# A change to a kernel

A Trainium2 kernel in raw Bass. Each change is traced through the code before it is run; then its result is given, and at the end why.

## The inputs

The reference program's inputs, by name, type and shape:

~~~text
r_dense_x: float32 [2048, 128]
ids: int32 [2048, 26]
tbl_0: float32 [1250, 128]
tbl_1: float32 [125000, 128]
tbl_2: float32 [1000, 128]
tbl_3: float32 [1000, 128]
tbl_4: float32 [12500, 128]
tbl_5: float32 [1250, 128]
tbl_6: float32 [12500, 128]
tbl_7: float32 [12500, 128]
tbl_8: float32 [1250, 128]
tbl_9: float32 [1250, 128]
tbl_10: float32 [12500, 128]
tbl_11: float32 [12500, 128]
tbl_12: float32 [1250, 128]
tbl_13: float32 [12500, 128]
tbl_14: float32 [1000, 128]
tbl_15: float32 [1000, 128]
tbl_16: float32 [12500, 128]
tbl_17: float32 [1000, 128]
tbl_18: float32 [12500, 128]
tbl_19: float32 [1250, 128]
tbl_20: float32 [1250, 128]
tbl_21: float32 [1250, 128]
tbl_22: float32 [1000, 128]
tbl_23: float32 [1000, 128]
tbl_24: float32 [1250, 128]
tbl_25: float32 [1000, 128]
W_top1: float32 [479, 512]
b_top1: float32 [512]
W_top2: float32 [512, 256]
b_top2: float32 [256]
W_top3: float32 [256, 1]
~~~

## The kernel

This version passes the check below.

~~~python
from contextlib import ExitStack
import numpy as np
import concourse.bass as bass
from concourse import mybir
F32 = mybir.dt.float32
F32R = mybir.dt.float32r
I32 = mybir.dt.int32
ALU = mybir.AluOpType
ACT = mybir.ActivationFunctionType
P = 128
D = 128
TABLES = 26
F = TABLES + 1
HID1, HID2 = 512, 256
HALF = 2 * P
TILES, HALVES = 16, 8
VROWS, SPRAYED = 125, 112
CHUNKS = [8] * 8
KEPT = len(CHUNKS)
CHUNK_AT = [sum(CHUNKS[:n]) for n in range(KEPT + 1)]
UNIT = 2
UNITS = CHUNK_AT[KEPT] // UNIT
HOTS = 10
IDS = 3
PAIRS = (KEPT + 1) // 2
PAIR = [range(2 * p, min(2 * p + 2, KEPT)) for p in range(PAIRS)]
WHOLE_FIRST = 4
SPLIT_AT = {n: i for i, n in enumerate([*range(WHOLE_FIRST, KEPT), *range(WHOLE_FIRST)])}
SIZES = sorted(set(CHUNKS))
ROW_NO_AT = {n: sum(SIZES[:i]) for i, n in enumerate(SIZES)}
GATHERED = TABLES - KEPT
GROUPS = [range(f, min(f + 4, GATHERED)) for f in range(0, GATHERED, 4)]
TURNS = len(GROUPS)
ROWS = GATHERED + 12
FEATS = 2
FOUR = 4 * F
BATCH = 8
BATCHES = 4
GROUPED = P // 4
FROM_ROW = (0, 0, 0, 64)
PLACE = (0, 1, 2, 0)
PLACES = 3
WIDTH = 3
RECTS = [(3, 5), (6, 8), (9, 11), (12, 14), (15, 18), (18, 20), (21, 24), (24, 26), (1, 2)]
RECT_AT = [sum(x[1] for x in RECTS[:n]) for n in range(len(RECTS))]
ZP_CHUNKS = 4
PACK = 16 * 4 * len(RECTS)
PACKS = [(i, j) for i in range(len(RECTS)) for j in range(4)]
LAST_BY_SP, LAST_BY_ACT, LAST_BY_POOL = PACKS[:17], PACKS[17:30], PACKS[30:]
OUTS = 7
def feat_turns():
    order = [("ids", 0, n) for n in range(PAIRS)]
    for n in range(PAIRS):
        order += [("pair", 0, n), ("tile", 0, n)]
    order += [("tile", 0, PAIRS), ("ids", 1, 0), ("ids", 1, 1)]
    for t in range(1, TILES):
        h = t // 2
        if t % 2 == 0:
            order += [("tile", t, 0), ("pair", h, 2), ("tile", t, 1), ("ids", h + 1, 0), ("ids", h + 1, 1),
                      ("pair", h, 3), ("tile", t, 2), ("tile", t, 3), ("tile", t, 4)]
        elif h + 1 < HALVES:
            order += [("tile", t, 0), ("tile", t, 1), ("ids", h + 1, 2), ("pair", h + 1, 0), ("tile", t, 2),
                      ("ids", h + 1, 3), ("pair", h + 1, 1), ("tile", t, 3), ("tile", t, 4)]
        else:
            order += [("tile", t, n) for n in range(TURNS)]
    return {x: n for n, x in enumerate(x for x in order if x[0] == "tile" or x[1] < HALVES)}
FEAT_AT = feat_turns()
def units_before(h, n):
    return UNITS * h + CHUNK_AT[n] // UNIT
def row_at(t, f):
    return (GATHERED * t + f) % ROWS
def turns_before(t, f):
    x = GATHERED * t + f - ROWS
    return 0 if x < 0 else TURNS * (x // GATHERED) + x % GATHERED // 4 + 1
def bass_dlrm_tower(nc, dense_t, ids_gathered, ids_kept, gathered, kept, w1, b1, w2, b2, w3, out):
    with ExitStack() as ctx:
        def sb(name, shape, dt=F32):
            return ctx.enter_context(nc.sbuf_tensor(name, shape, dt))
        def lo(name, shape):
            at = (nc.sbuf_base + 31) // 32 * 32
            part = ctx.enter_context(nc.sbuf_tensor(name, shape, F32R, align_bytes=32))
            return part, nc.alloc_sbuf_tensor_at(f"{name}_before", shape, F32, offset=at)
        def pb(name, shape):
            return ctx.enter_context(nc.psum_tensor(name, shape, F32))
        def sem(name):
            return ctx.enter_context(nc.semaphore(name))
        ident, ident_r = sb("ident", [P, P]), sb("ident_r", [P, PAIRS], F32R)
        row_int, row_no = sb("row_int", [P, sum(SIZES)], I32), sb("row_no", [P, sum(SIZES)])
        table_hi = sb("table_hi", [VROWS, CHUNK_AT[KEPT], D], F32R)
        table_lo, table = lo("table_lo", [VROWS, CHUNK_AT[KEPT], D])
        ids_now = sb("ids_now", [P, TILES, GATHERED], I32)
        rows = sb("rows", [P, ROWS, D])
        at = (nc.sbuf_base + 31) // 32 * 32
        ids_few_no = ctx.enter_context(nc.sbuf_tensor("ids_few_no", [P, 2, HALF], F32R, align_bytes=32))
        ids_few = nc.alloc_sbuf_tensor_at("ids_few", [PAIRS, 2, HALF], I32, offset=at)
        ids_all = sb("ids_all", [P, IDS, 2, HALF])
        hot = sb("hot", [P, HOTS, UNIT, HALF], F32R)
        dense = sb("dense", [P, HALF])
        feat = [sb(f"feat{i}", [P, P * F]) for i in range(FEATS)]
        stage = sb("stage", [P, KEPT, P])
        z = sb("z", [P, 2 * PLACES, TABLES, GROUPED])
        zp_hi = sb("zp_hi", [P, 8, ZP_CHUNKS, GROUPED], F32R)
        zp_lo, zp = zip(*[lo(f"zp_lo{i}", [P, 8, ZP_CHUNKS, GROUPED]) for i in range(2)])
        w1_hi = sb("w1_hi", [P, ZP_CHUNKS, HID1], F32R)
        w1_lo, w1_sb = lo("w1_lo", [P, ZP_CHUNKS, HID1])
        w2_hi = sb("w2_hi", [P, HID1 // P, HID2], F32R)
        w2_lo, w2_sb = lo("w2_lo", [P, HID1 // P, HID2])
        w3_sb = sb("w3_sb", [P, HID2 // P])
        b1_sb = sb("b1_sb", [P, HID1 // P])
        b2_sb = sb("b2_sb", [P, HID2 // P])
        hid1_hi = sb("hid1_hi", [P, HID1 // P, HALF], F32R)
        hid1_lo, hid1 = lo("hid1_lo", [P, HID1 // P, HALF])
        hid2 = sb("hid2", [P, HID2 // P, HALF])
        y = hid2[0:1, 0, :]
        ps_feat = [pb(f"ps_feat{i}", [P, 512]) for i in range(2)]
        ps_gram = [pb(f"ps_gram{i}", [P, BATCH, P]) for i in range(2)]
        ps_mlp = [pb(f"ps_mlp{i}", [P, 512]) for i in range(2)]
        constants_set = sem("constants_set")
        ident_ready = sem("ident_ready")
        row_no_ready = sem("row_no_ready")
        weights_landed = sem("weights_landed")
        biases_landed = sem("biases_landed")
        weights_hi, weights_split = sem("weights_hi"), sem("weights_split")
        table_landed = [sem(f"table_landed{n}") for n in range(KEPT)]
        hi_ready, lo_ready = sem("hi_ready"), sem("lo_ready")
        ids_landed = sem("ids_landed")
        rows_landed = [[sem(f"rows_landed{i}_{n}") for n in range(TURNS)] for i in range(2)]
        ids_few_landed, ids_few_ready = sem("ids_few_landed"), sem("ids_few_ready")
        ids_spread = sem("ids_spread")
        dense_landed, dense_put = sem("dense_landed"), sem("dense_put")
        hot_built, hot_free = sem("hot_built"), sem("hot_free")
        turned, emptied = sem("turned"), sem("emptied")
        unstaged = sem("unstaged")
        gram_done = sem("gram_done")
        z_by_act, z_by_dve = sem("z_by_act"), sem("z_by_dve")
        packed = [sem(f"packed{i}") for i in range(2)]
        packed_by_pool = sem("packed_by_pool")
        packed_dense = [sem(f"packed_dense{i}") for i in range(2)]
        zp_hi_ready, zp_lo_ready = sem("zp_hi_ready"), sem("zp_lo_ready")
        hid1_hi_ready, hid1_lo_ready = sem("hid1_hi_ready"), sem("hid1_lo_ready")
        mlp_done, mlp_copied = sem("mlp_done"), sem("mlp_copied")
        y_written = sem("y_written")
        last_gram = ps_gram[0][:].rearrange("p (i a) b -> p i (a b)", i=2)
        block = ctx.enter_context(nc.Block())
        def mlp_bank(at):
            n = at - OUTS * (HALVES - 1)
            return ps_feat[n] if n in (0, 1) else last_gram[:, n - 2, :] if n in (2, 3) else ps_mlp[at % 2]
        def feature(t, first, stop):
            return feat[t % FEATS][:].rearrange("d (c j f) -> d f j c", j=4, f=F)[:, first:stop, :, :]
        def by_group(x):
            return x.rearrange("d f (j c) -> d f j c", j=4)
        def load_table(eng, n):
            x = kept[n].rearrange("(p c) d -> p (c d)", c=CHUNKS[n])
            for rows_of in (slice(0, SPRAYED), slice(SPRAYED, VROWS)):
                eng.dma_start(table[rows_of, CHUNK_AT[n]:CHUNK_AT[n + 1], :].rearrange("p c d -> p (c d)"),
                              x[rows_of, :]).then_inc(table_landed[n], 16)
        def pack_rects(eng, t, rects, done=None):
            h = t // 2
            eng.wait_ge(z_by_dve, BATCHES // 2 * (t + 1) + (t == TILES - 1))
            eng.wait_ge(z_by_act, BATCHES // 2 * (t + 1))
            for i, j in rects:
                (g, height), at = RECTS[i], RECT_AT[i]
                eng.dma_start(zp[h % 2][at:at + height, 4 * (t % 2) + j, 0:WIDTH, :],
                              z[F * j:F * j + height, PLACES * (t % 2) + PLACE[j], g - 1:g - 1 + WIDTH, :]
                              ).then_inc(done or packed[t % 2], 16)
        @block.sync
        def _(sp):
            def load_ids(h):
                if h > 0:
                    sp.wait_ge(ids_spread, PAIRS * h)
                else:
                    sp.wait_ge(constants_set, 2)
                sp.dma_start(ids_few[:], ids_kept[:, h * HALF:(h + 1) * HALF].rearrange("(p k) s -> p k s", k=2)
                             ).then_inc(ids_few_landed, 16)
            def load_dense(h):
                if h > 0:
                    sp.wait_ge(dense_put, 2 * h)
                sp.dma_start(dense[:], dense_t[:, h * HALF:(h + 1) * HALF]).then_inc(dense_landed, 16)
            def pack(t):
                h = t // 2
                if t % 2 == 0:
                    if h >= 2:
                        sp.wait_ge(mlp_done, OUTS * (h - 2) + HID1 // P)
                    sp.dma_start(zp[h % 2][:, :, ZP_CHUNKS - 1, :], dense_t[:, h * HALF:(h + 1) * HALF].rearrange(
                        "d (j c) -> d j c", c=GROUPED)).then_inc(packed_dense[h % 2], 16)
                pack_rects(sp, t, PACKS if t < TILES - 1 else LAST_BY_SP)
            load_ids(0)
            for n in range(KEPT):
                load_table(sp, n)
            load_dense(0)
            load_ids(1)
            sp.dma_start(w1_sb[:], w1).then_inc(weights_landed, 16)
            sp.dma_start(w2_sb[:], w2.rearrange("(k p) m -> p k m", p=P)).then_inc(weights_landed, 16)
            sp.dma_start(w3_sb[:], w3).then_inc(biases_landed, 16)
            sp.dma_start(b1_sb[:], b1).then_inc(biases_landed, 16)
            sp.dma_start(b2_sb[:], b2).then_inc(biases_landed, 16)
            load_dense(1)
            for t in range(2, TILES + 2):
                h = t // 2
                more = h + 1 < HALVES
                if t % 2 == 0 and more:
                    load_ids(h + 1)
                pack(t - 2)
                if t % 2 == 1 and more:
                    load_dense(h + 1)
        @block.gpsimd
        def _(pool):
            for n in SIZES:
                nc.gpsimd.iota(row_int[:, ROW_NO_AT[n]:ROW_NO_AT[n] + n], [[1, n]], base=0, channel_multiplier=n
                               ).then_inc(row_no_ready, 1)
            pool.wait_ge(constants_set, 1)
            nc.gpsimd.affine_select(out=ident[:], in_=ident[:], compare_op=ALU.not_equal, fill=1.0, base=0,
                                    pattern=[[-1, P]], channel_multiplier=1).then_inc(ident_ready, 1)
            pool.wait_ge(ids_landed, 16)
            for t in range(TILES):
                for n, group in enumerate(GROUPS):
                    if turns_before(t, group.stop - 1) > 0:
                        pool.wait_ge(turned, turns_before(t, group.stop - 1))
                    for f in group:
                        nc.gpsimd.indirect_dma_start(
                            rows[:, row_at(t, f), :], None, gathered[f],
                            bass.IndirectOffsetOnAxis(ap=ids_now[:, t, f:f + 1], axis=0),
                        ).then_inc(rows_landed[t % 2][n], 16)
            pack_rects(pool, TILES - 1, LAST_BY_POOL, packed_by_pool)
        @block.tensor
        def _(pe):
            def bank_free(at):
                if at >= 2:
                    pe.wait_ge(emptied, at - 1)
            def turn(t, n):
                at = FEAT_AT["tile", t, n]
                pe.wait_ge(rows_landed[t % 2][n], 16 * len(GROUPS[n]) * (t // 2 + 1))
                bank_free(at)
                for k, f in enumerate(GROUPS[n]):
                    mm = nc.tensor.transpose(ps_feat[at % 2][:, k * P:(k + 1) * P], rows[:, row_at(t, f), :], ident[:])
                mm.then_inc(turned, 1)
            def spread_ids(h, p):
                if h >= HALVES:
                    return
                at = FEAT_AT["ids", h, p]
                if p == 0:
                    pe.wait_ge(ids_few_ready, h + 1)
                bank_free(at)
                nc.tensor.matmul(ps_feat[at % 2][:], ident_r[:, p:p + 1].broadcast_to([P, P]),
                                 ids_few_no[:].rearrange("p k s -> p (k s)"), start=True, stop=True).then_inc(ids_spread, 1)
            def look_up(h, p):
                if h >= HALVES:
                    return
                at = FEAT_AT["pair", h, p]
                bank_free(at)
                for k, n in enumerate(PAIR[p]):
                    result = ps_feat[at % 2][:, k * HALF:(k + 1) * HALF]
                    whole = h == 0 and n < WHOLE_FIRST
                    if whole:
                        pe.wait_ge(table_landed[n], 16 * 2)
                    elif h <= 1:
                        pe.wait_ge(lo_ready, SPLIT_AT[n] + 1)
                    for i in range(CHUNKS[n] // UNIT):
                        u = units_before(h, n) + i
                        pe.wait_ge(hot_built, u + 1)
                        for c in range(UNIT):
                            ch = UNIT * i + c
                            first, last = ch == 0, ch == CHUNKS[n] - 1
                            columns = hot[0:VROWS, u % HOTS, c, :]
                            if whole:
                                mm = nc.tensor.matmul(result, table[:, CHUNK_AT[n] + ch, :], columns.bitcast(F32),
                                                      start=first, stop=last)
                            else:
                                nc.tensor.matmul(result, table_hi[:, CHUNK_AT[n] + ch, :], columns,
                                                 start=first, stop=False)
                                mm = nc.tensor.matmul(result, table_lo[:, CHUNK_AT[n] + ch, :], columns,
                                                      start=False, stop=last)
                        mm.then_inc(hot_free, 1)
            def products(t, b):
                x = feat[t % FEATS]
                if b == 0:
                    pe.wait_ge(emptied, max(FEAT_AT["tile", t, TURNS - 1], FEAT_AT["pair", t // 2, PAIRS - 1]) + 1)
                    pe.wait_ge(dense_put, t + 1)
                    if t % 2 == 1:
                        pe.wait_ge(unstaged, t // 2 + 1)
                at = BATCHES * t + b
                if at >= 2:
                    pe.wait_ge([z_by_dve, z_by_act][at % 2], at // 2)
                for c in range(BATCH):
                    four = x[:, FOUR * (BATCH * b + c):FOUR * (BATCH * b + c + 1)]
                    mm = nc.tensor.matmul(ps_gram[at % 2][0:FOUR, c, 0:FOUR], four, four, start=True, stop=True)
                mm.then_inc(gram_done, 1)
            def chunk(x, c):
                return x[:, :, c, :] if len(x.shape) == 4 else x[:, c, :]
            def split_matmuls(at, w_hi, w_lo, x_hi, x_lo, n):
                if at >= 2:
                    pe.wait_ge(mlp_copied, at - 1)
                for c in range(ZP_CHUNKS):
                    for k, (w, x) in enumerate([(w_hi, x_hi), (w_hi, x_lo), (w_lo, x_hi)]):
                        mm = nc.tensor.matmul(ps_mlp[at % 2][:, 0:HALF], w[:, c, n * P:(n + 1) * P], chunk(x, c),
                                              start=(c == 0 and k == 0), stop=(c == ZP_CHUNKS - 1 and k == 2))
                mm.then_inc(mlp_done, 1)
            def three(at, w_hi, w_lo, x_hi, x_lo, n, c, first, last):
                for k, (w, x) in enumerate([(w_hi, x_hi), (w_hi, x_lo), (w_lo, x_hi)]):
                    mm = nc.tensor.matmul(mlp_bank(at)[:, 0:HALF], w[:, c, n * P:(n + 1) * P], chunk(x, c),
                                          start=(first and k == 0), stop=(last and k == 2))
                return mm
            def last_layer1_dense():
                h = HALVES - 1
                pe.wait_ge(zp_lo_ready, h + 1)
                pe.wait_ge(emptied, len(FEAT_AT))
                for n in range(HID1 // P):
                    if n == 2:
                        pe.wait_ge(z_by_dve, BATCHES // 2 * TILES)
                    three(OUTS * h + n, w1_hi, w1_lo, zp_hi, zp_lo[h % 2], n, ZP_CHUNKS - 1, True, False)
            def last_layer1():
                h = HALVES - 1
                pe.wait_ge(zp_lo_ready, h + 3)
                for n in range(HID1 // P):
                    for c in range(ZP_CHUNKS - 1):
                        mm = three(OUTS * h + n, w1_hi, w1_lo, zp_hi, zp_lo[h % 2], n, c, False, c == ZP_CHUNKS - 2)
                    mm.then_inc(mlp_done, 1)
            def last_layer2():
                h = HALVES - 1
                at = OUTS * h + HID1 // P
                for c in range(HID1 // P):
                    pe.wait_ge(hid1_lo_ready, HID1 // P * h + c + 1)
                    if c == 0:
                        pe.wait_ge(mlp_copied, OUTS * h)
                    for n in range(HID2 // P):
                        mm = three(at + n, w2_hi, w2_lo, hid1_hi, hid1_lo, n, c, c == 0, c == HID1 // P - 1)
                        if c == HID1 // P - 1:
                            mm.then_inc(mlp_done, 1)
            def layer1(h, n):
                if h < 0:
                    return
                if n == 0:
                    pe.wait_ge(zp_lo_ready, h + 1)
                    if h == 0:
                        pe.wait_ge(weights_split, 2)
                split_matmuls(OUTS * h + n, w1_hi, w1_lo, zp_hi, zp_lo[h % 2], n)
            def layer2(h, n):
                if h < 0:
                    return
                if n == 0:
                    pe.wait_ge(hid1_lo_ready, HID1 // P * (h + 1))
                split_matmuls(OUTS * h + HID1 // P + n, w2_hi, w2_lo, hid1_hi, hid1_lo, n)
            def layer3(h):
                if h < 0:
                    return
                if h == 0:
                    pe.wait_ge(biases_landed, 16 * 3)
                at = OUTS * h + OUTS - 1
                pe.wait_ge(mlp_copied, at)
                for c in range(HID2 // P):
                    mm = nc.tensor.matmul(mlp_bank(at)[0:1, 0:HALF], w3_sb[:, c:c + 1], hid2[:, c, :],
                                          start=(c == 0), stop=(c == HID2 // P - 1))
                mm.then_inc(mlp_done, 1)
            def even(t):
                h = t // 2
                products(t - 1, 0)
                turn(t, 0)
                products(t - 1, 1)
                look_up(h, 2)
                turn(t, 1)
                products(t - 1, 2)
                spread_ids(h + 1, 0)
                products(t - 1, 3)
                spread_ids(h + 1, 1)
                look_up(h, 3)
                turn(t, 2)
                layer2(h - 3, 0)
                turn(t, 3)
                turn(t, 4)
                layer2(h - 3, 1)
            def odd(t):
                h = t // 2
                products(t - 1, 0)
                turn(t, 0)
                products(t - 1, 1)
                layer3(h - 3)
                turn(t, 1)
                products(t - 1, 2)
                spread_ids(h + 1, 2)
                products(t - 1, 3)
                look_up(h + 1, 0)
                turn(t, 2)
                layer1(h - 2, 0)
                spread_ids(h + 1, 3)
                layer1(h - 2, 1)
                look_up(h + 1, 1)
                turn(t, 3)
                layer1(h - 2, 2)
                turn(t, 4)
                layer1(h - 2, 3)
            def last_odd(t):
                h = t // 2
                products(t - 1, 0)
                turn(t, 0)
                products(t - 1, 1)
                layer3(h - 3)
                turn(t, 1)
                layer1(h - 2, 0)
                products(t - 1, 2)
                layer1(h - 2, 1)
                layer1(h - 2, 2)
                turn(t, 2)
                layer1(h - 2, 3)
                products(t - 1, 3)
                layer2(h - 2, 0)
                layer2(h - 2, 1)
                turn(t, 3)
                layer3(h - 2)
                layer1(h - 1, 0)
                layer1(h - 1, 1)
                turn(t, 4)
                layer1(h - 1, 2)
            pe.wait_ge(ident_ready, 2)
            for p in range(PAIRS):
                spread_ids(0, p)
            for n in range(PAIRS):
                look_up(0, n)
                turn(0, n)
            turn(0, PAIRS)
            spread_ids(1, 0)
            spread_ids(1, 1)
            odd(1)
            for t in range(2, TILES - 2, 2):
                even(t)
                odd(t + 1)
            even(TILES - 2)
            last_odd(TILES - 1)
            for b in range(BATCHES):
                products(TILES - 1, b)
            h = HALVES - 2
            layer1(h, 3)
            last_layer1_dense()
            layer2(h, 0)
            layer2(h, 1)
            layer3(h)
            last_layer1()
            last_layer2()
            layer3(h + 1)
        def copy_products(eng, copy, done, t, b, groups=range(BATCH)):
            at = BATCHES * t + b
            eng.wait_ge(gram_done, at + 1)
            if t >= 2 and b < 2:
                eng.wait_ge(packed[t % 2], PACK * (t // 2))
            first, stop = groups[0], groups[-1] + 1
            for j in range(4):
                rows_of = slice(FROM_ROW[j], F * (j + 1))
                op = copy(z[rows_of, PLACES * (t % 2) + PLACE[j], :, BATCH * b + first:BATCH * b + stop],
                          ps_gram[at % 2][rows_of, first:stop, F * j + 1:F * (j + 1)].rearrange("p c g -> p g c"))
            op.then_inc(done, 1)
        @block.scalar
        def _(act):
            copy = nc.scalar.copy
            def empty_turn(t, n):
                at = FEAT_AT["tile", t, n]
                act.wait_ge(turned, TURNS * t + n + 1)
                if t >= FEATS and n == 0:
                    act.wait_ge(gram_done, BATCHES * (t - FEATS + 1))
                group = GROUPS[n]
                copy(feature(t, group.start, group.stop),
                     by_group(ps_feat[at % 2][:, 0:P * len(group)].rearrange("d (f s) -> d f s", s=P))
                     ).then_inc(emptied, 1)
            def empty_pair(h, p):
                if h >= HALVES:
                    return
                at = FEAT_AT["pair", h, p]
                first, stop = PAIR[p].start, PAIR[p].stop
                act.wait_ge(hot_free, units_before(h, stop))
                found = ps_feat[at % 2][:, 0:HALF * len(PAIR[p])].rearrange("d (f s) -> d f s", s=HALF)
                if p == 0 and h >= 1:
                    act.wait_ge(gram_done, BATCHES * (2 * h - 1))
                copy(feature(2 * h, GATHERED + first, GATHERED + stop), by_group(found[:, :, 0:P]))
                if p == 0 and h >= 1:
                    act.wait_ge(unstaged, h)
                copy(stage[:, first:stop, :], found[:, :, P:HALF]).then_inc(emptied, 1)
            def number_ids(h):
                if h >= HALVES:
                    return
                act.wait_ge(ids_few_landed, 16 * (h + 1))
                copy(ids_few_no[0:PAIRS, :, :], ids_few[:]).then_inc(ids_few_ready, 1)
            def empty_ids(h, p):
                if h >= HALVES:
                    return
                at, no = FEAT_AT["ids", h, p], PAIRS * h + p
                act.wait_ge(ids_spread, no + 1)
                if no >= IDS:
                    old = no - IDS
                    act.wait_ge(hot_built, units_before(old // PAIRS, PAIR[old % PAIRS].stop))
                copy(ids_all[:, no % IDS, :, :].rearrange("p k s -> p (k s)"), ps_feat[at % 2][:]).then_inc(emptied, 1)
            def unstage(t):
                act.wait_ge(emptied, FEAT_AT["pair", t // 2, PAIRS - 1] + 1)
                if t >= FEATS:
                    act.wait_ge(gram_done, BATCHES * (t - FEATS + 1))
                copy(feature(t, GATHERED, TABLES), by_group(stage[:])).then_inc(unstaged, 1)
            def take(t, b, groups=range(BATCH)):
                copy_products(act, copy, z_by_act, t, b, groups)
            def zp_packed(t):
                by_pool = 16 * len(LAST_BY_POOL) if t == TILES - 1 else 0
                act.wait_ge(packed[t % 2], PACK * (t // 2 + 1) - by_pool)
                if by_pool > 0:
                    act.wait_ge(packed_by_pool, by_pool)
            def split_zp(h, chunks=slice(0, ZP_CHUNKS), js=slice(0, 8)):
                copy(zp_hi[:, js, chunks, :], zp[h % 2][:, js, chunks, :]).then_inc(zp_hi_ready, 1)
            def split_half(h):
                if h < 0:
                    return
                if h >= 1:
                    act.wait_ge(mlp_done, OUTS * (h - 1) + HID1 // P)
                zp_packed(2 * h)
                zp_packed(2 * h + 1)
                act.wait_ge(packed_dense[h % 2], 16 * (h // 2 + 1))
                split_zp(h)
            def result1(h, n):
                if h < 0:
                    return
                at = OUTS * h + n
                if n == 0 and h == 0:
                    act.wait_ge(biases_landed, 16 * 3)
                act.wait_ge(mlp_done, at + 1)
                nc.scalar.activation(hid1[:, n, :], mlp_bank(at)[:, 0:HALF], ACT.Relu,
                                     bias=b1_sb[:, n:n + 1]).then_inc(mlp_copied, 1)
                act.wait_ge(mlp_copied, at + 1)
                copy(hid1_hi[:, n, :], hid1[:, n, :]).then_inc(hid1_hi_ready, 1)
            def result2(h, n):
                if h < 0:
                    return
                at = OUTS * h + HID1 // P + n
                act.wait_ge(mlp_done, at + 1)
                if n == 0 and h > 0:
                    act.wait_ge(y_written, 16 * h)
                nc.scalar.activation(hid2[:, n, :], mlp_bank(at)[:, 0:HALF], ACT.Relu,
                                     bias=b2_sb[:, n:n + 1]).then_inc(mlp_copied, 1)
            def store_y(h):
                if h < 0:
                    return
                at = OUTS * h + OUTS - 1
                act.wait_ge(mlp_done, at + 1)
                copy(y, mlp_bank(at)[0:1, 0:HALF]).then_inc(mlp_copied, 1)
                act.wait_ge(mlp_copied, at + 1)
                act.dma_start(out[h * HALF:(h + 1) * HALF, :].rearrange("b o -> o b"), y).then_inc(y_written, 16)
            def even(t):
                h = t // 2
                empty_turn(t, 0)
                take(t - 1, 1)
                number_ids(h + 1)
                empty_pair(h, 2)
                empty_turn(t, 1)
                empty_ids(h + 1, 0)
                take(t - 1, 3)
                empty_ids(h + 1, 1)
                split_half(h - 2)
                empty_pair(h, 3)
                empty_turn(t, 2)
                result2(h - 3, 0)
                empty_turn(t, 3)
                empty_turn(t, 4)
                result2(h - 3, 1)
            def odd(t):
                h = t // 2
                empty_turn(t, 0)
                take(t - 1, 1)
                store_y(h - 3)
                empty_turn(t, 1)
                empty_ids(h + 1, 2)
                take(t - 1, 3)
                unstage(t)
                empty_pair(h + 1, 0)
                empty_turn(t, 2)
                result1(h - 2, 0)
                empty_ids(h + 1, 3)
                result1(h - 2, 1)
                empty_pair(h + 1, 1)
                empty_turn(t, 3)
                result1(h - 2, 2)
                empty_turn(t, 4)
                result1(h - 2, 3)
            def last_odd(t):
                h = t // 2
                empty_turn(t, 0)
                take(t - 1, 1)
                store_y(h - 3)
                empty_turn(t, 1)
                unstage(t)
                result1(h - 2, 0)
                result1(h - 2, 1)
                result1(h - 2, 2)
                empty_turn(t, 2)
                result1(h - 2, 3)
                split_half(h - 1)
                take(t - 1, 3)
                result2(h - 2, 0)
                result2(h - 2, 1)
                empty_turn(t, 3)
                store_y(h - 2)
                result1(h - 1, 0)
                result1(h - 1, 1)
                empty_turn(t, 4)
                result1(h - 1, 2)
            def split_table(n):
                act.wait_ge(table_landed[n], 16 * 2)
                chunks = slice(CHUNK_AT[n], CHUNK_AT[n + 1])
                copy(table_hi[:, chunks, :], table[:, chunks, :]).then_inc(hi_ready, 1)
            act.dma_start(ids_now[:].rearrange("p t f -> p (t f)"), ids_gathered).then_inc(ids_landed, 16)
            number_ids(0)
            for p in range(PAIRS):
                empty_ids(0, p)
            empty_pair(0, 0)
            empty_turn(0, 0)
            for n in (4, 5, 6):
                split_table(n)
            empty_pair(0, 1)
            empty_turn(0, 1)
            for n in (7, 0, 1):
                split_table(n)
            empty_pair(0, 2)
            empty_turn(0, 2)
            number_ids(1)
            for n in (2, 3):
                split_table(n)
            empty_pair(0, 3)
            empty_turn(0, 3)
            empty_turn(0, 4)
            empty_ids(1, 0)
            empty_ids(1, 1)
            odd(1)
            for t in range(2, TILES - 2, 2):
                even(t)
                if t == 2:
                    act.wait_ge(weights_landed, 16 * 2)
                    copy(w1_hi[:], w1_sb[:]).then_inc(weights_hi, 1)
                    copy(w2_hi[:], w2_sb[:]).then_inc(weights_hi, 1)
                odd(t + 1)
            even(TILES - 2)
            last_odd(TILES - 1)
            h = HALVES - 2
            take(TILES - 1, 1)
            take(TILES - 1, 3, range(BATCH // 2))
            act.wait_ge(packed_dense[(h + 1) % 2], 16 * ((h + 1) // 2 + 1))
            act.wait_ge(mlp_done, OUTS * h + HID1 // P)
            split_zp(h + 1, slice(ZP_CHUNKS - 1, ZP_CHUNKS))
            result1(h, 3)
            pack_rects(act, TILES - 1, LAST_BY_ACT)
            result2(h, 0)
            zp_packed(TILES - 2)
            split_zp(h + 1, slice(0, ZP_CHUNKS - 1), slice(0, 4))
            result2(h, 1)
            zp_packed(TILES - 1)
            split_zp(h + 1, slice(0, ZP_CHUNKS - 1), slice(4, 8))
            store_y(h)
            for n in range(HID1 // P):
                result1(h + 1, n)
            result2(h + 1, 0)
            result2(h + 1, 1)
            store_y(h + 1)
            act.wait_ge(y_written, 16 * HALVES)
        @block.vector
        def _(dve):
            copy = nc.vector.tensor_copy
            def rest(lo, x, hi):
                return nc.vector.tensor_tensor(lo, x, hi.bitcast(F32), ALU.subtract)
            def build(h, p):
                if h >= HALVES:
                    return
                dve.wait_ge(emptied, FEAT_AT["ids", h, p] + 1)
                ids = ids_all[:, (PAIRS * h + p) % IDS, :, :]
                for k, n in enumerate(PAIR[p]):
                    no = ROW_NO_AT[CHUNKS[n]]
                    for i in range(CHUNKS[n] // UNIT):
                        u = units_before(h, n) + i
                        if u >= HOTS:
                            dve.wait_ge(hot_free, u - HOTS + 1)
                        for c in range(UNIT):
                            op = nc.vector.tensor_scalar(hot[0:VROWS, u % HOTS, c, :], ids[0:VROWS, k, :],
                                                         row_no[0:VROWS, no + UNIT * i + c:no + UNIT * i + c + 1], None,
                                                         ALU.is_equal)
                        op.then_inc(hot_built, 1)
            def put_dense(t):
                dve.wait_ge(dense_landed, 16 * (t // 2 + 1))
                if t >= FEATS:
                    dve.wait_ge(gram_done, BATCHES * (t - FEATS + 1))
                copy(feature(t, TABLES, F)[:, 0, :, :],
                     dense[:, P * (t % 2):P * (t % 2 + 1)].rearrange("d (j c) -> d j c", j=4)).then_inc(dense_put, 1)
            def take(t, b, groups=range(BATCH)):
                copy_products(dve, copy, z_by_dve, t, b, groups)
            def rest_zp(h, part=0, chunks=slice(0, ZP_CHUNKS), js=slice(0, 8)):
                if h < 0:
                    return
                dve.wait_ge(zp_hi_ready, h + part + 1)
                rest(zp_lo[h % 2][:, js, chunks, :], zp[h % 2][:, js, chunks, :], zp_hi[:, js, chunks, :]
                     ).then_inc(zp_lo_ready, 1)
            def rest_hid1(h, n):
                if h < 0:
                    return
                dve.wait_ge(hid1_hi_ready, HID1 // P * h + n + 1)
                rest(hid1_lo[:, n, :], hid1[:, n, :], hid1_hi[:, n, :]).then_inc(hid1_lo_ready, 1)
            def even(t):
                h = t // 2
                take(t - 1, 0)
                rest_hid1(h - 3, 3)
                build(h, 3)
                take(t - 1, 2)
                put_dense(t)
                build(h + 1, 0)
                rest_zp(h - 2)
            def odd(t):
                h = t // 2
                take(t - 1, 0)
                take(t - 1, 2)
                put_dense(t)
                build(h + 1, 1)
                rest_hid1(h - 2, 0)
                rest_hid1(h - 2, 1)
                build(h + 1, 2)
                rest_hid1(h - 2, 2)
            def last_odd(t):
                h = t // 2
                take(t - 1, 0)
                put_dense(t)
                rest_hid1(h - 2, 0)
                take(t - 1, 2)
                for n in range(1, HID1 // P):
                    rest_hid1(h - 2, n)
                rest_zp(h - 1)
                for n in range(3):
                    rest_hid1(h - 1, n)
            def split_table(n):
                dve.wait_ge(hi_ready, SPLIT_AT[n] + 1)
                if n < WHOLE_FIRST:
                    dve.wait_ge(hot_free, units_before(0, n + 1))
                chunks = slice(CHUNK_AT[n], CHUNK_AT[n + 1])
                rest(table_lo[:, chunks, :], table[:, chunks, :], table_hi[:, chunks, :]).then_inc(lo_ready, 1)
            nc.vector.memset(ident[:], 0.0).then_inc(constants_set, 1)
            nc.vector.memset(ids_few_no[:].bitcast(F32), 0.0).then_inc(constants_set, 1)
            dve.wait_ge(row_no_ready, len(SIZES))
            copy(row_no[:], row_int[:]).then_inc(row_no_ready, 1)
            dve.wait_ge(ident_ready, 1)
            copy(ident_r[:], ident[:, 0:PAIRS]).then_inc(ident_ready, 1)
            dve.wait_ge(row_no_ready, len(SIZES) + 1)
            build(0, 0)
            build(0, 1)
            build(0, 2)
            for n in range(WHOLE_FIRST, KEPT):
                split_table(n)
            put_dense(0)
            build(0, 3)
            split_table(0)
            split_table(1)
            take(0, 0)
            split_table(2)
            build(1, 0)
            split_table(3)
            take(0, 2)
            put_dense(1)
            build(1, 1)
            build(1, 2)
            for t in range(2, TILES - 2, 2):
                even(t)
                if t == 2:
                    dve.wait_ge(weights_hi, 2)
                    rest(w1_lo[:], w1_sb[:], w1_hi[:]).then_inc(weights_split, 1)
                    rest(w2_lo[:], w2_sb[:], w2_hi[:]).then_inc(weights_split, 1)
                odd(t + 1)
            even(TILES - 2)
            last_odd(TILES - 1)
            h = HALVES - 2
            take(TILES - 1, 0)
            take(TILES - 1, 2)
            take(TILES - 1, 3, range(BATCH // 2, BATCH))
            rest_zp(h + 1, 0, slice(ZP_CHUNKS - 1, ZP_CHUNKS))
            rest_hid1(h, 3)
            rest_zp(h + 1, 1, slice(0, ZP_CHUNKS - 1), slice(0, 4))
            rest_zp(h + 1, 2, slice(0, ZP_CHUNKS - 1), slice(4, 8))
            for n in range(HID1 // P):
                rest_hid1(h + 1, n)
def lay_out_w1(w1, order):
    w = np.zeros((P, ZP_CHUNKS, w1.shape[1]), w1.dtype)
    i, j = np.triu_indices(F, k=1)
    row = np.full((F, F), -1)
    row[i, j] = row[j, i] = np.arange(len(i))
    done = set()
    for (first, height), at in zip(RECTS, RECT_AT):
        for c in range(WIDTH):
            g = first + c
            if g in done:
                continue
            done.add(g)
            n = min(g, height)
            w[at:at + n, c] = w1[row[order[:n], order[g]]]
    w[:, ZP_CHUNKS - 1] = w1[len(i):]
    return w
def kernel(**inputs):
    import concourse.bacc as bacc
    from concourse.bass_utils import run_bass_kernel_spmd
    x = {k: np.asarray(v) for k, v in inputs.items()}
    tables = [x[f"tbl_{f}"] for f in range(TABLES)]
    kept = sorted(range(TABLES), key=lambda f: len(tables[f]))[:KEPT]
    gathered = [f for f in range(TABLES) if f not in kept]
    order = np.array(gathered + kept + [TABLES])
    arrays = {"in_dense_t": np.ascontiguousarray(x["r_dense_x"].T)}
    arrays["in_ids_gathered"] = np.ascontiguousarray(
        x["ids"][:, gathered].reshape(TILES, P, GATHERED).transpose(1, 0, 2).reshape(P, TILES * GATHERED))
    arrays["in_ids_kept"] = np.ascontiguousarray(x["ids"][:, kept].T)
    for f in range(TABLES):
        arrays[f"in_tbl_{f}"] = tables[f]
    arrays["in_w1"] = lay_out_w1(x["W_top1"], order)
    arrays["in_b1"] = np.ascontiguousarray(x["b_top1"].reshape(-1, P).T)
    arrays["in_w2"] = x["W_top2"]
    arrays["in_b2"] = np.ascontiguousarray(x["b_top2"].reshape(-1, P).T)
    arrays["in_w3"] = np.ascontiguousarray(x["W_top3"].reshape(-1, P).T)
    nc = bacc.Bacc("TRN2", target_bir_lowering=False, num_devices=1)
    aps = {k: nc.dram_tensor(k, a.shape, mybir.dt.from_np(a.dtype), kind="ExternalInput").ap()
           for k, a in arrays.items()}
    out = nc.dram_tensor("out_y", (x["ids"].shape[0], 1), F32, kind="ExternalOutput").ap()
    bass_dlrm_tower(nc, aps["in_dense_t"], aps["in_ids_gathered"], aps["in_ids_kept"],
                    [aps[f"in_tbl_{f}"] for f in gathered], [aps[f"in_tbl_{f}"] for f in kept],
                    aps["in_w1"], aps["in_b1"], aps["in_w2"], aps["in_b2"], aps["in_w3"], out)
    r = run_bass_kernel_spmd(nc, [arrays], core_ids=[0])
    return r.results[0]["out_y"]
~~~

## The check

Each version is built for the chip and then run in the instruction-level simulator with its race detector on. The run must end, and the outputs must be finite and agree with the reference within bounds. A version can fail by a data race, a semaphore race, a deadlock, NaN or inf, wrong values, a read of memory that it has not written, or a refusal by the build. The simulator fills memory that was never written with NaN and refuses most reads of bytes that still belong to an earlier tile.

## Change 1, to the kernel above

~~~diff
--- before.py
+++ after.py
@@ -15,13 +15,13 @@
 HALF = 2 * P
 TILES, HALVES = 16, 8
 VROWS, SPRAYED = 125, 112
-CHUNKS = [8] * 8
+CHUNKS = [8] * 8 + [10]
 KEPT = len(CHUNKS)
 CHUNK_AT = [sum(CHUNKS[:n]) for n in range(KEPT + 1)]
 UNIT = 2
 UNITS = CHUNK_AT[KEPT] // UNIT
-HOTS = 10
-IDS = 3
+HOTS = 8
+IDS = 2
 PAIRS = (KEPT + 1) // 2
 PAIR = [range(2 * p, min(2 * p + 2, KEPT)) for p in range(PAIRS)]
 WHOLE_FIRST = 4
@@ -31,7 +31,7 @@
 GATHERED = TABLES - KEPT
 GROUPS = [range(f, min(f + 4, GATHERED)) for f in range(0, GATHERED, 4)]
 TURNS = len(GROUPS)
-ROWS = GATHERED + 12
+ROWS = GATHERED + 6
 FEATS = 2
 FOUR = 4 * F
 BATCH = 8
@@ -49,18 +49,19 @@
 LAST_BY_SP, LAST_BY_ACT, LAST_BY_POOL = PACKS[:17], PACKS[17:30], PACKS[30:]
 OUTS = 7
 def feat_turns():
-    order = [("ids", 0, n) for n in range(PAIRS)]
+    order = [("ids", 0, 0), ("ids", 0, 1)]
     for n in range(PAIRS):
         order += [("pair", 0, n), ("tile", 0, n)]
-    order += [("tile", 0, PAIRS), ("ids", 1, 0), ("ids", 1, 1)]
+        order += [("ids", 0, n + 2)] if n + 2 < PAIRS else [("ids", 1, 0)] if n + 2 == PAIRS else []
+    order += [("ids", 1, 1), ("ids", 1, 2)]
     for t in range(1, TILES):
         h = t // 2
         if t % 2 == 0:
-            order += [("tile", t, 0), ("pair", h, 2), ("tile", t, 1), ("ids", h + 1, 0), ("ids", h + 1, 1),
-                      ("pair", h, 3), ("tile", t, 2), ("tile", t, 3), ("tile", t, 4)]
+            order += [("tile", t, 0), ("pair", h, 2), ("tile", t, 1), ("ids", h + 1, 0), ("pair", h, 3),
+                      ("ids", h + 1, 1), ("tile", t, 2), ("pair", h, 4), ("tile", t, 3), ("ids", h + 1, 2), ("tile", t, 4)]
         elif h + 1 < HALVES:
-            order += [("tile", t, 0), ("tile", t, 1), ("ids", h + 1, 2), ("pair", h + 1, 0), ("tile", t, 2),
-                      ("ids", h + 1, 3), ("pair", h + 1, 1), ("tile", t, 3), ("tile", t, 4)]
+            order += [("tile", t, 0), ("tile", t, 1), ("pair", h + 1, 0), ("ids", h + 1, 3), ("tile", t, 2),
+                      ("pair", h + 1, 1), ("tile", t, 3), ("ids", h + 1, 4), ("tile", t, 4)]
         else:
             order += [("tile", t, n) for n in range(TURNS)]
     return {x: n for n, x in enumerate(x for x in order if x[0] == "tile" or x[1] < HALVES)}
@@ -170,8 +171,11 @@
                     sp.wait_ge(ids_spread, PAIRS * h)
                 else:
                     sp.wait_ge(constants_set, 2)
-                sp.dma_start(ids_few[:], ids_kept[:, h * HALF:(h + 1) * HALF].rearrange("(p k) s -> p k s", k=2)
+                at = slice(h * HALF, (h + 1) * HALF)
+                sp.dma_start(ids_few[0:PAIRS - 1, :, :], ids_kept[0:KEPT - 1, at].rearrange("(p k) s -> p k s", k=2)
                              ).then_inc(ids_few_landed, 16)
+                for k in range(2):
+                    sp.dma_start(ids_few[PAIRS - 1:PAIRS, k, :], ids_kept[KEPT - 1:KEPT, at]).then_inc(ids_few_landed, 16)
             def load_dense(h):
                 if h > 0:
                     sp.wait_ge(dense_put, 2 * h)
@@ -188,12 +192,12 @@
             for n in range(KEPT):
                 load_table(sp, n)
             load_dense(0)
-            load_ids(1)
             sp.dma_start(w1_sb[:], w1).then_inc(weights_landed, 16)
             sp.dma_start(w2_sb[:], w2.rearrange("(k p) m -> p k m", p=P)).then_inc(weights_landed, 16)
             sp.dma_start(w3_sb[:], w3).then_inc(biases_landed, 16)
             sp.dma_start(b1_sb[:], b1).then_inc(biases_landed, 16)
             sp.dma_start(b2_sb[:], b2).then_inc(biases_landed, 16)
+            load_ids(1)
             load_dense(1)
             for t in range(2, TILES + 2):
                 h = t // 2
@@ -241,8 +245,10 @@
                 if p == 0:
                     pe.wait_ge(ids_few_ready, h + 1)
                 bank_free(at)
-                nc.tensor.matmul(ps_feat[at % 2][:], ident_r[:, p:p + 1].broadcast_to([P, P]),
-                                 ids_few_no[:].rearrange("p k s -> p (k s)"), start=True, stop=True).then_inc(ids_spread, 1)
+                n = len(PAIR[p])
+                nc.tensor.matmul(ps_feat[at % 2][:, 0:HALF * n], ident_r[:, p:p + 1].broadcast_to([P, P]),
+                                 ids_few_no[:, 0:n, :].rearrange("p k s -> p (k s)"), start=True, stop=True
+                                 ).then_inc(ids_spread, 1)
             def look_up(h, p):
                 if h >= HALVES:
                     return
@@ -360,12 +366,14 @@
                 turn(t, 1)
                 products(t - 1, 2)
                 spread_ids(h + 1, 0)
+                look_up(h, 3)
+                spread_ids(h + 1, 1)
+                layer2(h - 3, 0)
+                turn(t, 2)
+                look_up(h, 4)
+                turn(t, 3)
                 products(t - 1, 3)
-                spread_ids(h + 1, 1)
-                look_up(h, 3)
-                turn(t, 2)
-                layer2(h - 3, 0)
-                turn(t, 3)
+                spread_ids(h + 1, 2)
                 turn(t, 4)
                 layer2(h - 3, 1)
             def odd(t):
@@ -376,16 +384,16 @@
                 layer3(h - 3)
                 turn(t, 1)
                 products(t - 1, 2)
-                spread_ids(h + 1, 2)
+                look_up(h + 1, 0)
                 products(t - 1, 3)
-                look_up(h + 1, 0)
+                spread_ids(h + 1, 3)
+                layer1(h - 2, 0)
                 turn(t, 2)
-                layer1(h - 2, 0)
-                spread_ids(h + 1, 3)
                 layer1(h - 2, 1)
                 look_up(h + 1, 1)
                 turn(t, 3)
                 layer1(h - 2, 2)
+                spread_ids(h + 1, 4)
                 turn(t, 4)
                 layer1(h - 2, 3)
             def last_odd(t):
@@ -411,14 +419,17 @@
                 turn(t, 4)
                 layer1(h - 1, 2)
             pe.wait_ge(ident_ready, 2)
-            for p in range(PAIRS):
-                spread_ids(0, p)
+            spread_ids(0, 0)
+            spread_ids(0, 1)
             for n in range(PAIRS):
                 look_up(0, n)
                 turn(0, n)
-            turn(0, PAIRS)
-            spread_ids(1, 0)
+                if n + 2 < PAIRS:
+                    spread_ids(0, n + 2)
+                elif n + 2 == PAIRS:
+                    spread_ids(1, 0)
             spread_ids(1, 1)
+            spread_ids(1, 2)
             odd(1)
             for t in range(2, TILES - 2, 2):
                 even(t)
@@ -475,7 +486,7 @@
             def number_ids(h):
                 if h >= HALVES:
                     return
-                act.wait_ge(ids_few_landed, 16 * (h + 1))
+                act.wait_ge(ids_few_landed, 16 * 3 * (h + 1))
                 copy(ids_few_no[0:PAIRS, :, :], ids_few[:]).then_inc(ids_few_ready, 1)
             def empty_ids(h, p):
                 if h >= HALVES:
@@ -485,7 +496,9 @@
                 if no >= IDS:
                     old = no - IDS
                     act.wait_ge(hot_built, units_before(old // PAIRS, PAIR[old % PAIRS].stop))
-                copy(ids_all[:, no % IDS, :, :].rearrange("p k s -> p (k s)"), ps_feat[at % 2][:]).then_inc(emptied, 1)
+                n = len(PAIR[p])
+                copy(ids_all[:, no % IDS, 0:n, :].rearrange("p k s -> p (k s)"), ps_feat[at % 2][:, 0:HALF * n]
+                     ).then_inc(emptied, 1)
             def unstage(t):
                 act.wait_ge(emptied, FEAT_AT["pair", t // 2, PAIRS - 1] + 1)
                 if t >= FEATS:
@@ -545,13 +558,15 @@
                 empty_pair(h, 2)
                 empty_turn(t, 1)
                 empty_ids(h + 1, 0)
+                empty_pair(h, 3)
+                empty_ids(h + 1, 1)
+                result2(h - 3, 0)
+                empty_turn(t, 2)
+                split_half(h - 2)
+                empty_pair(h, 4)
+                empty_turn(t, 3)
                 take(t - 1, 3)
-                empty_ids(h + 1, 1)
-                split_half(h - 2)
-                empty_pair(h, 3)
-                empty_turn(t, 2)
-                result2(h - 3, 0)
-                empty_turn(t, 3)
+                empty_ids(h + 1, 2)
                 empty_turn(t, 4)
                 result2(h - 3, 1)
             def odd(t):
@@ -560,17 +575,17 @@
                 take(t - 1, 1)
                 store_y(h - 3)
                 empty_turn(t, 1)
-                empty_ids(h + 1, 2)
-                take(t - 1, 3)
                 unstage(t)
                 empty_pair(h + 1, 0)
+                take(t - 1, 3)
+                empty_ids(h + 1, 3)
+                result1(h - 2, 0)
                 empty_turn(t, 2)
-                result1(h - 2, 0)
-                empty_ids(h + 1, 3)
                 result1(h - 2, 1)
                 empty_pair(h + 1, 1)
                 empty_turn(t, 3)
                 result1(h - 2, 2)
+                empty_ids(h + 1, 4)
                 empty_turn(t, 4)
                 result1(h - 2, 3)
             def last_odd(t):
@@ -601,26 +616,33 @@
                 copy(table_hi[:, chunks, :], table[:, chunks, :]).then_inc(hi_ready, 1)
             act.dma_start(ids_now[:].rearrange("p t f -> p (t f)"), ids_gathered).then_inc(ids_landed, 16)
             number_ids(0)
-            for p in range(PAIRS):
-                empty_ids(0, p)
+            empty_ids(0, 0)
+            empty_ids(0, 1)
             empty_pair(0, 0)
             empty_turn(0, 0)
+            empty_ids(0, 2)
             for n in (4, 5, 6):
                 split_table(n)
             empty_pair(0, 1)
             empty_turn(0, 1)
-            for n in (7, 0, 1):
-                split_table(n)
+            empty_ids(0, 3)
+            split_table(7)
+            split_table(8)
             empty_pair(0, 2)
             empty_turn(0, 2)
+            empty_ids(0, 4)
             number_ids(1)
-            for n in (2, 3):
-                split_table(n)
+            split_table(0)
+            split_table(1)
             empty_pair(0, 3)
             empty_turn(0, 3)
+            empty_ids(1, 0)
+            empty_pair(0, 4)
             empty_turn(0, 4)
-            empty_ids(1, 0)
             empty_ids(1, 1)
+            split_table(2)
+            split_table(3)
+            empty_ids(1, 2)
             odd(1)
             for t in range(2, TILES - 2, 2):
                 even(t)
@@ -698,6 +720,7 @@
                 rest_hid1(h - 3, 3)
                 build(h, 3)
                 take(t - 1, 2)
+                build(h, 4)
                 put_dense(t)
                 build(h + 1, 0)
                 rest_zp(h - 2)
@@ -737,16 +760,20 @@
             dve.wait_ge(row_no_ready, len(SIZES) + 1)
             build(0, 0)
             build(0, 1)
+            split_table(4)
+            split_table(5)
             build(0, 2)
-            for n in range(WHOLE_FIRST, KEPT):
-                split_table(n)
+            split_table(6)
+            split_table(7)
+            build(0, 3)
+            split_table(8)
             put_dense(0)
-            build(0, 3)
+            build(0, 4)
             split_table(0)
             split_table(1)
+            build(1, 0)
             take(0, 0)
             split_table(2)
-            build(1, 0)
             split_table(3)
             take(0, 2)
             put_dense(1)
~~~

### Trace

1. Hunks in diff order.
- Constants: `CHUNKS` gains a 10, HOTS 8, IDS 2, `ROWS = GATHERED + 6`. KEPT 9, CHUNK_AT[9]=74, UNITS 37, PAIRS 5 (last has one table), GATHERED 17, TURNS 5, ROWS 23, SIZES [8,10].
- `feat_turns`: new order of the `ps_feat` bank uses.
- `load_ids`: three DMAs into `ids_few`; `load_ids(1)` moves behind the weights.
- PE: `spread_ids` narrows; `even`, `odd` and startup reorder.
- ACT: `number_ids` waits 48 per half; `empty_ids` narrows; `even`, `odd`, startup and `split_table` reorder.
- DVE: `build(h, 4)` added; startup reordered.

2. Does SBUF still hold? Bytes per partition, padded to 32: ident 512, ident_r 32, row_int and row_no 192; tables 2×37888=75776; ids_now 1088; rows 11776; ids_few_no 2048; ids_all 4096; hot 16384; dense 1024; feat 27648; stage 4608; z 19968; zp_hi 4096; zp_lo 8192; w1 16384; w2 8192; w3, b1, b2 96; hid1 8192; hid2 2048. The sum is 212352. The Trainium skill's SBUF page leaves 224−16, about 208 KiB. There are about 500 bytes spare; the old sum was 211264. It fits, narrowly; any further builder reservation is not printed.

3. Do the bank numbers agree across the lists? Startup: ids00=0, ids01=1, pair0=2, tile0=3, ids02=4, pair1=5, tile1=6, ids03=7, pair2=8, tile2=9, ids04=10, pair3=11, tile3=12, ids10=13, pair4=14, tile4=15, ids11=16, ids12=17. The PE loop issues exactly that, and ACT empties in the same sequence with splits between. Even t in all three lists: tile0, pair2, tile1, ids0, pair3, ids1, tile2, pair4, tile3, ids2, tile4. Odd t: tile0, tile1, pair0, ids3, tile2, pair1, tile3, ids4, tile4. `bank_free` waits `at - 1`, so each bank's previous user is emptied before the overwrite.

4. Are the new bytes of the id buffer written? `ids_few[0:4]` takes eight rows; partition 4 gets row 8 in both k=0 and k=1. `copy(ids_few_no[0:PAIRS...` therefore reads only landed bytes. Three DMAs give 48, and the wait is `16 * 3 * (h + 1)`: only the full count satisfies it. The next load waits `ids_spread` 5h, after every PE read of that half. For p=4 only k=0 is spread, emptied and built, so the unwritten half of that `ids_all` slot is never read.

5. Can two `ids_all` slots be overwritten early? Slot is (5h+p)%2. ids02 is no=2 and old=0: it waits `hot_built` 8. ids10 is no=5, old=(0,3): 32. ids11: old=(0,4), stop 9, 37. ids12: old=(1,0), 45. Each names the previous user of the slot, so it closes on these waits.

6. Does the smaller ring deadlock at startup? Units 0–7 are built; units 8–15 need hot_free 1–8, given by `look_up(0,0)`, which needs landed tables, those built units and emptied 1. DVE then stops at split 4 on hi_ready 1. ACT reaches it after pair0, turn0 and ids02 (hot_built 8, met). build(0,2) needs emptied 5, given by ids02, and hot_free up to 16, met because unit 15 was built before the splits. Pair 2 needs lo_ready 1 and 2, done. Splits 6, 7: ACT reaches 7 after ids03 (hot_built 16, met). build(0,3) needs hot_free 24; split 8 precedes build(0,4), so pair 4 gets lo_ready 5. build(0,4) makes units 32–36, needing hot_free up to 29.

7. Does DVE split 0 hang on `number_ids(1)`? SP issues `load_ids(1)` after loads that wait for nothing but `constants_set`; ids_spread 5 comes from `spread_ids(0,4)` behind tile2. ACT reaches `number_ids(1)` after emptying ids04 (hot_built 24, built). It proceeds. build(1,0) needs emptied 14 and hot_free 37: ids10 waits for hot_built 32, pair 4 follows. ACT ids12 waits 45, which build(1,0) supplies before `take(0,0)`. No cycle appears.

8. Split ordering: ACT does 4,5,6,7,8,0,1,2,3, and SPLIT_AT numbers them 0..8; DVE does the same sequence. Tables 0–3 are read whole at h=0, and `dve.wait_ge(hot_free, units_before(0, n + 1))` covers overwriting `table`.

9. First odd trip. `empty_pair(1,0)` waits gram_done 4, whereas PE issues `products(0,3)` after `look_up(1,0)`. That product needs z_by_act 1, from `take(0,1)` earlier on ACT, so it runs. ids13 waits hot_built 53 from build(1,1), which needs hot_free 45 only. ids14 waits 61 from build(1,2), needing hot_free 53 from `look_up(1,1)`, earlier on PE.

10. Even trip t=2. ids20 waits 69, from build(1,3), needing hot_free 61 by `look_up(1,2)`. ids21 waits 74 from build(1,4), units 69–73, needing hot_free up to 66, inside `look_up(1,3)`, which precedes `spread_ids(2,1)`. build(2,0) needs hot_free 74 from `look_up(1,4)`, issued before `products(1,3)`. ids22 waits 82, which follows. Here `take(1,3)` after turn 3 matches `products(1,3)` after `turn(t, 3)`.

11. Do the moved MLP steps lock? `split_half(h-2)` waits only on packs of tiles t−4, t−3 and on layer1(h−3), all earlier. DVE reaches `rest_zp` last, after both builds. In odd, `rest_hid1(h-2,0)` needs result1 behind ids3, whose hot_built comes from build(h+1,1), already issued; rest 1 precedes build(h+1,2), and `layer1(h-2,1)` precedes `look_up(h+1,1)`. The order of mlp_done is unchanged: layer2, layer3, layer1.

12. Rows ring: for t=1, f=16, x=17+16−23=10, so turned 3 is needed, tile 0 group 2. Tile t+2 is 34 items ahead of tile t, more than 23, so a `rows_landed` count cannot mix. The iota pair gives row_no_ready 2, the copy 3; `len(SIZES)` matches.

13. Last trips: even(14) has h+1=8, and `spread_ids`, `empty_ids`, `build` and `number_ids` return; the filter drops those keys. Pair (7,4) is looked up and emptied there, before unstage(15), whose wait uses PAIRS−1.

14. No fault was found. The riskiest access is the reuse of the two `ids_all` slots, closed by `act.wait_ge(hot_built, units_before(old // PAIRS, PAIR[old % PAIRS].stop))`. The residual doubt is the margin of about 500 bytes. The forecast is a pass.

Verdict before the run: it passes the check (chance of passing: 82 in 100).

### Result

The version passed the check.

## Why change 1 passed

A near version read memory that it had not written, or went out of bounds:

~~~text
RuntimeError: Attempt to read data for sbuf tensor ids_few_50 (id: 16) accessed memory that's potentially conflicting with
  - ids_few_no (line 95, 
~~~

From that version to this one:

~~~diff
--- before.py
+++ after.py
@@ -175,5 +175,6 @@
                 sp.dma_start(ids_few[0:PAIRS - 1, :, :], ids_kept[0:KEPT - 1, at].rearrange("(p k) s -> p k s", k=2)
                              ).then_inc(ids_few_landed, 16)
-                sp.dma_start(ids_few[PAIRS - 1:PAIRS, 0, :], ids_kept[KEPT - 1:KEPT, at]).then_inc(ids_few_landed, 16)
+                for k in range(2):
+                    sp.dma_start(ids_few[PAIRS - 1:PAIRS, k, :], ids_kept[KEPT - 1:KEPT, at]).then_inc(ids_few_landed, 16)
             def load_dense(h):
                 if h > 0:
@@ -486,5 +487,5 @@
                 if h >= HALVES:
                     return
-                act.wait_ge(ids_few_landed, 16 * 2 * (h + 1))
+                act.wait_ge(ids_few_landed, 16 * 3 * (h + 1))
                 copy(ids_few_no[0:PAIRS, :, :], ids_few[:]).then_inc(ids_few_ready, 1)
             def empty_ids(h, p):
~~~

It holds because every byte that `number_ids` reads is written under the name `ids_few` beforehand. `ids_few` and `ids_few_no` share one offset. The bytes are first zeroed by `memset(ids_few_no[:].bitcast(F32), 0.0)`, and in each half the copy into `ids_few_no[0:PAIRS, :, :]` takes them back. The source, `ids_few[:]`, covers 5 partitions and both `k`. KEPT is 9, so the last partition has only one table. `ids_few[0:PAIRS - 1, :, :]` fills eight rows, and `for k in range(2)` fills both `k` of partition 4, the second with a duplicate of row 8. Three DMAs of 16 match `16 * 3 * (h + 1)`.

The near version filled only `ids_few[PAIRS - 1:PAIRS, 0, :]` and waited for `16 * 2 * (h + 1)`, yet still copied `ids_few[:]`. Partition 4, `k` = 1 therefore still belonged to `ids_few_no`. That fits the message, which names `ids_few` as read and `ids_few_no` as the conflict; it prints no index, but the repair differs only in filling these bytes and counting that load, and it passed.

The rule, that the simulator refuses most reads of bytes that still belong to another tensor, comes from the check and the message. On a chip the extra half would probably do no harm: it holds the memset's zeros, no spread for p = 4 reads it, and the spreads for p < 4, which do read it, weight partition 4 by zero (not run).

The trace in hindsight. Step 4 decided it: it found that partition 4 is written "in both k=0 and k=1" and that the count of 48 matches three DMAs. One step is false. Step 11 says `split_half` "waits only on packs of tiles t−4, t−3 and on layer1(h−3)"; it also waits on `packed_dense[h % 2]`. SP issues that DMA before the even tile's pack, so the conclusion stands. The same step's "after both builds" counts short: DVE's `even` has three, `build(h, 3)`, `build(h, 4)` and `build(h + 1, 0)`, and `rest_zp` follows all of them. The other counts agree on recounting, among them 212352 bytes, hot_built 53, 61, 69, 74 and 82, and `turned` 3. Step 14 ranked the `ids_all` slots as riskiest, but the near run points to the fill of step 4. Step 2 left open a builder reservation that is not printed; the pass settles for this build that the space suffices.

To carry over. When a change makes a group count odd and a buffer shares its bytes with another tensor, check that the loads write, under the name that is read, every element of the full-slice copy, the padding half included, and that the semaphore count includes the extra load.
